# A change to a kernel

A Trainium2 kernel in raw Bass. Each change is traced through the code before it is run; then its result is given, and at the end why.

## The inputs

From the reference program:

~~~python
kernel_name = 'mk_decoder_preln_d1_seqx_r8_0a733c'
~~~

The reference program's inputs, by name, type and shape:

~~~text
x: float32 [32, 64, 512]
ctx_4096: float32 [32, 64, 512]
pos_BxS2: int32 [32, 64]
mask_BxSxS2_ik0: int32 [32, 64, 64]
L0_attn_w_q: float32 [512, 512]
L0_attn_w_k: float32 [512, 512]
L0_attn_w_v: float32 [512, 512]
L0_attn_w_o: float32 [512, 512]
L0_xattn_Wq: float32 [512, 4096]
L0_xattn_Wk: float32 [512, 1024]
L0_xattn_Wv: float32 [512, 1024]
L0_xattn_Wo: float32 [4096, 512]
L0_ffn_gate: float32 [8, 16]
L0_ffn_kernel: float32 [512, 512]
L0_ffn_bias: float32 [512]
L0_ffn_lora_A: float32 [16, 32, 512]
L0_ffn_lora_B: float32 [16, 512, 32]
L0_ffn_lora_A_shared: float32 [32, 512]
L0_ffn_lora_B_shared: float32 [512, 32]
~~~

## The kernel

This version passes the check below. Parts that the changes do not touch are left out, as marked.

~~~python
import numpy as np
import concourse.bass as bass
from concourse import mybir
F32 = mybir.dt.float32
F32R = mybir.dt.float32r
I32 = mybir.dt.int32
ALU = mybir.AluOpType
ACT = mybir.ActivationFunctionType
AX = mybir.AxisListType
P = 128
BATCH, SEQ, HIDDEN = 32, 64, 512
TOKENS = BATCH * SEQ
TILES = TOKENS // P
BLOCK = 512
NB = TOKENS // BLOCK
TPB = BLOCK // P
KC = HIDDEN // P
EPS = 1e-5
H1, D1 = 32, 16
HPG1 = P // D1
G1 = H1 // HPG1
QSETS, KSETS = 2, 4
# ... lines 23 to 28 left out
LB, NLORA, RANK = 8, 16, 32
NPC = P // RANK
NCH = NLORA // NPC
def need(engine, semaphore, value):
    if not isinstance(value, int) or value > 0:
        engine.wait_ge(semaphore, value)
# ... lines 35 to 38 left out
def product3(nc, out, chunks, before=lambda c: None):
    last = len(chunks) - 1
    for c, (lh, ll, rh, rl) in enumerate(chunks):
# ... lines 42 to 44 left out
        mm = nc.tensor.matmul(out, ll, rh, start=False, stop=(c == last))
    return mm
# ... lines 47 to 57 left out
class Memory:
    def __init__(self, nc, stack, prefix):
        self.nc, self.stack, self.prefix = nc, stack, prefix
    def sb(self, name, shape, dt=F32):
        return self.stack.enter_context(self.nc.sbuf_tensor(self.prefix + name, shape, dt))
    def ps(self, name, shape=(P, 512)):
        return self.stack.enter_context(self.nc.psum_tensor(self.prefix + name, list(shape), F32))
    def sem(self, name):
        return self.stack.enter_context(self.nc.semaphore(self.prefix + name))
class Norm:
# ... lines 68 to 74 left out
    def finish_vector(self, nc, dve):
# ... lines 76 to 79 left out
        nc.vector.tensor_scalar(self.sd[:, :], self.mv[:, :, 1], EPS, None, ALU.add).then_inc(self.var, 1)
        dve.wait_ge(self.root, self.index + 1)
        nc.vector.reciprocal(self.rstd[:, :], self.sd[:, :]).then_inc(self.norm, 1)
# ... lines 83 to 86 left out
    def apply(self, nc, out, t):
        return nc.vector.tensor_scalar(out, self.x[:, ds(t, 1), :].squeeze(1) if not isinstance(t, int) else self.x[:, t, :],
                                       self.mv[:, ds(t, 1), 0], self.rstd[:, ds(t, 1)], ALU.subtract, ALU.mult)
def transpose_chunks(nc, out, src, ident):
    for c in range(KC):
        tr = nc.tensor.transpose(out[:, c * P:(c + 1) * P], src[:, c * P:(c + 1) * P], ident[:, :])
    return tr
def norm_and_values(nc, stack_type, norm1, xt_hi, xt_lo, v1, ident, wv_dram):
    with stack_type() as stack:
# ... lines 96 to 101 left out
        ps_t = [m.ps(f"ps_t{u}") for u in range(2)]
        ps_v = [m.ps(f"ps_v{u}") for u in range(2)]
# ... lines 104 to 120 left out
        def _(act):
            norm1.finish_scalar(nc, act)
            def copy_values(n):
                need(act, v_done, n + 1)
                nc.scalar.activation(v1[:, ds(n, 1), :], ps_v[slot_of[0]][:, :].unsqueeze(1), ACT.Copy).then_inc(v_copied, 1)
            slot_of = [0]
            def body(n, u):
                need(act, transposed, n + 1)
                need(act, v_done, n - 1)
                nc.scalar.activation(t_hi[u][:, :, :], ps_t[u][:, :].rearrange("p (c n) -> p c n", c=KC), ACT.Copy)
                nc.scalar.activation(xt_hi[:, :, ds(n * P, P)], ps_t[u][:, :].rearrange("p (c n) -> p c n", c=KC), ACT.Copy).then_inc(all_hi, 1)
                slot_of[0] = 1 - u
                if isinstance(n, int) and n == 0:
                    act.wait_ge(w_in, 16)
                    nc.scalar.activation(wv_hi[:, :, :], wv_raw[:, :, :], ACT.Copy).then_inc(w_hi, 1)
# ... lines 136 to 141 left out
        def _(dve):
# ... lines 143 to 147 left out
            def body(n, u):
# ... lines 149 to 152 left out
                nc.vector.tensor_tensor(t_lo[u][:, :, :], ps_t[u][:, :].rearrange("p (c n) -> p c n", c=KC),
                                        t_hi[u][:, :, :], ALU.subtract).then_inc(tile_lo, 1)
                if isinstance(n, int) and n == 0:
                    dve.wait_ge(w_hi, 1)
                    nc.vector.tensor_tensor(wv_lo[:, :, :], wv_raw[:, :, :], wv_hi[:, :, :], ALU.subtract).then_inc(w_ready, 1)
# ... lines 158 to 175 left out
                transpose_chunks(nc, ps_t[u], xn[u], ident).then_inc(transposed, 1)
                if isinstance(n, int) and n == 1:
                    pe.wait_ge(w_ready, 1)
                if exists(n - 1, TILES):
                    values(n - 1, 1 - u)
            tiles(pe, body)
            values(TILES - 1, 1)
def self_attention(nc, stack_type, x, norm2, xt_hi, xt_lo, v1, ident, wq_dram, wk_dram, wo_dram, heads_dram):
    with stack_type() as stack:
        m = Memory(nc, stack, "p3_")
        SCALE = 1.0 / float(np.sqrt(np.float32(D1)))
        ITS = G1 * NB
        UNITS, UB = 4, BLOCK // SEQ // 4
        UNITS_ALL = ITS * UNITS
        BB = BLOCK // SEQ
        raw = {w: m.sb(f"raw_{w}", [P, KC, P]) for w in "qk"}
        w_hi = {w: m.sb(f"w{w}_hi", [P, KC, P], F32R) for w in "qk"}
        w_lo = {w: m.sb(f"w{w}_lo", [P, KC, P], F32R) for w in "qk"}
        wo_raw = m.sb("wo_raw", [P, HIDDEN])
        wo_hi, wo_lo = m.sb("wo_hi", [P, HIDDEN], F32R), m.sb("wo_lo", [P, HIDDEN], F32R)
        heads = m.sb("heads", [P, QSETS + KSETS])
        q_x = [m.sb(f"q_x{i}", [P, BB, QSETS, SEQ]) for i in range(2)]
        k_x = [m.sb(f"k_x{i}", [P, BB, KSETS, SEQ]) for i in range(2)]
# ... lines 199 to 213 stand in the diff
        ready = {w: m.sem(f"ready_{w}") for w in "qko"}
        heads_in, zeroed = m.sem("heads_in"), m.sem("zeroed")
# ... lines 216 to 222 stand in the diff
            return it // NB
        def block_of(it):
            return it % NB
        @block.sync
        def _(sp):
            sp.dma_start(heads[:, :], heads_dram).then_inc(heads_in, 16)
            for g in range(G1):
                need(sp, ready["q"], g)
                sp.dma_start(raw["q"][:, :, :], wq_dram[:, :, g * P:(g + 1) * P]).then_inc(raw_in["q"], 16)
                need(sp, ready["k"], g)
                sp.dma_start(raw["k"][:, :, :], wk_dram[:, :, g * P:(g + 1) * P]).then_inc(raw_in["k"], 16)
                need(sp, ready["o"], g)
                sp.dma_start(wo_raw[:, :], wo_dram[g * P:(g + 1) * P, :]).then_inc(raw_in["o"], 16)
        def split_hi(act, w, g, after, count):
            need(act, raw_in[w], (g + 1) * 16)
            need(act, after, count)
            dst, src = (wo_hi[:, :], wo_raw[:, :]) if w == "o" else (w_hi[w][:, :, :], raw[w][:, :, :])
            nc.scalar.activation(dst, src, ACT.Copy).then_inc(part_hi[w], 1)
        def split_lo(dve, w, g):
            need(dve, part_hi[w], g + 1)
            if w == "o":
                sub = nc.vector.tensor_tensor(wo_lo[:, :], wo_raw[:, :], wo_hi[:, :], ALU.subtract)
            else:
                sub = nc.vector.tensor_tensor(w_lo[w][:, :, :], raw[w][:, :, :], w_hi[w][:, :, :], ALU.subtract)
            sub.then_inc(ready[w], 1)
        @block.tensor
        def _(pe):
            def project(w, it):
                need(pe, ready[w], group_of(it) + 1)
                if w == "q":
                    need(pe, k_spread, it)
                else:
                    need(pe, q_spread, it + 1)
                tokens = slice(block_of(it) * BLOCK, (block_of(it) + 1) * BLOCK)
                product3(nc, ps_qk[:, :], [(w_hi[w][:, c, :], w_lo[w][:, c, :], xt_hi[:, c, tokens], xt_lo[:, c, tokens])
                                           for c in range(KC)]).then_inc(done[w], 1)
            def scores(n):
                it, u = n // UNITS, n % UNITS
                need(pe, q_spread, it + 1)
                need(pe, k_spread, it + 1)
                need(pe, s_shifted, n - 1)
                for r in range(UB):
                    b = u * UB + r
                    mm = nc.tensor.matmul(ps_s[n % 2][:, r * KSETS * SEQ:(r + 1) * KSETS * SEQ],
                                          q_x[it % 2][:, b, :, :].rearrange("p e q -> p (e q)"),
# ... lines 268 to 277 stand in the diff
                it, u = n // UNITS, n % UNITS
# ... lines 279 to 290 stand in the diff
                need(pe, out_lo, it + 1)
                need(pe, ready["o"], group_of(it) + 1)
                for t in tiles:
                    need(pe, y_added, it * TPB + t - 1)
                    product3(nc, ps_y[t % 2][:, :], [(o_hi[:, t * P:(t + 1) * P], o_lo[:, t * P:(t + 1) * P],
                                                      wo_hi[:, :], wo_lo[:, :])]).then_inc(y_done, 1)
            project("q", 0)
            project("k", 0)
            scores(0)
            scores(1)
            for n in range(UNITS_ALL):
                it, u = n // UNITS, n % UNITS
                more = it + 1 < ITS
                if u == 1 and more:
                    project("k", it + 1)
                if n + 2 < UNITS_ALL:
                    scores(n + 2)
                if u == 0 and more:
                    project("q", it + 1)
                turn(n)
                if u >= 2 and it > 0:
                    output(it - 1, (2 * u - 4, 2 * u - 3))
                if n > 0:
                    mix(n - 1)
            mix(UNITS_ALL - 1)
            output(ITS - 1, range(TPB))
        @block.scalar
        def _(act):
            def spread_q(it):
                need(act, done["q"], it + 1)
                need(act, s_done, (it - 1) * UNITS)
                for e in range(QSETS):
                    c = nc.scalar.activation(q_x[it % 2][:, :, e, :], ps_qk[:, :].rearrange("p (b q) -> p b q", q=SEQ), ACT.Copy,
                                             scale=heads[:, e:e + 1])
                c.then_inc(q_spread, 1)
            def spread_k(it):
                need(act, done["k"], it + 1)
                need(act, s_done, (it - 1) * UNITS)
                for j in range(KSETS):
                    c = nc.scalar.activation(k_x[it % 2][:, :, j, :], ps_qk[:, :].rearrange("p (b q) -> p b q", q=SEQ), ACT.Copy,
                                             scale=heads[:, QSETS + j:QSETS + j + 1])
# ... lines 332 to 347 stand in the diff
            act.wait_ge(heads_in, 16)
            spread_q(0)
            spread_k(0)
            exponentials(0)
            exponentials(1)
            for n in range(UNITS_ALL):
                it, u = n // UNITS, n % UNITS
                more = it + 1 < ITS
                if u == 1 and more:
                    spread_k(it + 1)
                if u == 1:
                    copy_turned(n)
                if n + 2 < UNITS_ALL:
                    exponentials(n + 2)
                if u == 0 and more:
                    spread_q(it + 1)
                if u != 1:
                    copy_turned(n)
                if u == 0 and it > 0:
                    outputs_hi(it - 1)
                if block_of(it) == NB - 2 and group_of(it) + 1 < G1:
                    if u == 2:
                        split_hi(act, "q", group_of(it) + 1, done["q"], it + 2)
                    if u == 3:
                        split_hi(act, "k", group_of(it) + 1, done["k"], it + 2)
                if u == 0 and block_of(it) == 1 and group_of(it) > 0:
                    split_hi(act, "o", group_of(it), y_done, (it - 1) * TPB)
            outputs_hi(ITS - 1)
        @block.vector
        def _(dve):
            def shift(n):
                sc = ps_s[n % 2][:, :].rearrange("p (j k) -> p j k", k=SEQ)
                need(dve, s_done, n + 1)
                nc.vector.tensor_reduce(mx[n % 2][:, :], sc, AX.X, ALU.max).then_inc(s_max, 1)
                need(dve, s_max, n + 1)
# ... lines 383 to 397 stand in the diff
                for r in range(2):
                    src = v1[r * SEQ:(r + 1) * SEQ, tiles, g * P:(g + 1) * P].rearrange("p t (c j d) -> p t c j d", j=2, d=D1)
                    for j in range(2):
                        dst = v_x[it % 2][j * SEQ:(j + 1) * SEQ, :, :, j * D1:(j + 1) * D1].rearrange("p (t r) c d -> p t r c d", r=2)
                        c = nc.vector.tensor_copy(dst[:, :, r, :, :], src[:, :, :, j, :])
                c.then_inc(v_ready, 1)
            def add(it, tiles):
                for t in tiles:
                    need(dve, y_done, it * TPB + t + 1)
                    need(dve, y_added, it * TPB + t)
                    xs = x[:, block_of(it) * TPB + t, :]
                    nc.vector.tensor_tensor(xs, ps_y[t % 2][:, :], xs, ALU.add).then_inc(y_added, 1)
                if group_of(it) == G1 - 1:
# ... lines 411 to 431 stand in the diff
                    place_values(it + 1)
                if block_of(it) == NB - 2 and u == 3 and group_of(it) + 1 < G1:
                    split_lo(dve, "q", group_of(it) + 1)
                if block_of(it) == NB - 1 and u == 0 and group_of(it) + 1 < G1:
# ... lines 436 to 454 stand in the diff
    return nc.vector.tensor_tensor(b[HALF:D2, :], ps[0:HALF, :], sin[0:HALF], ALU.mult)
def keys_and_values(nc, stack_type, x, norm1, ident, x_dram, ident_dram, pos_dram, table_dram, ctx_dram, wk_dram, wv_dram,
                    k_scr, v_scr, cos_scr, sin_scr):
    with stack_type() as stack:
        m = Memory(nc, stack, "p1_")
        NKV = KVH * D2
        NH = NKV // BLOCK
        cos_t, sin_t = m.sb("cos_t", [P, TOKENS]), m.sb("sin_t", [P, TOKENS])
        pos = m.sb("pos", [P, TILES], mybir.dt.uint32)
        rows = m.sb("rows", [P, TILES, 2 * D2])
        raw = {w: m.sb(f"raw_{w}", [P, KC, NKV]) for w in "kv"}
        w_hi = {w: m.sb(f"w{w}_hi", [P, KC, NKV], F32R) for w in "kv"}
        w_lo = {w: m.sb(f"w{w}_lo", [P, KC, NKV], F32R) for w in "kv"}
        c_raw = [raw["k"][:, :, 0:BLOCK]] + [raw["v"][:, :, 0:BLOCK]] * (NB - 1)
        c_hi, c_lo = ([m.sb(f"c_{part}{i}", [P, KC, BLOCK], F32R) for i in range(2)] for part in ("hi", "lo"))
        ra, rb = m.sb("ra", [P, BLOCK]), m.sb("rb", [P, BLOCK])
        k_out = [m.sb(f"k_out{i}", [P, BLOCK]) for i in range(2)]
        v_out = [m.sb(f"v_out{i}", [P, BLOCK]) for i in range(2)]
        ps_r = [m.ps(f"ps_r{i}") for i in range(2)]
        ps_k = [m.ps(f"ps_k{i}") for i in range(2)]
        ps_v = [m.ps(f"ps_v{i}") for i in range(2)]
        pos_in, id_in, row_in, row_turned, row_copied, tables_out = (
            m.sem(n) for n in ("pos_in", "id_in", "row_in", "row_turned", "row_copied", "tables_out"))
# ... lines 478 to 492 left out
        def _(sp):
            for c in range(KC):
                sp.dma_start(c_raw[0][:, c, :], ctx_dram[:, c, 0:BLOCK]).then_inc(c_in0[c], 16)
                sp.dma_start(raw["v"][:, c, 0:BLOCK], wv_dram[:, c, 0:BLOCK]).then_inc(v_raw_in[c], 16)
            sp.dma_start(ident[:, :], ident_dram).then_inc(id_in, 16)
            for c in range(KC):
                sp.dma_start(raw["v"][:, c, BLOCK:NKV], wv_dram[:, c, BLOCK:NKV]).then_inc(v_raw_in[KC + c], 16)
# ... lines 500 to 504 left out
            def store_tables(i):
                out, table = ((cos_scr, cos_t), (sin_scr, sin_t))[i % 2]
                cols = slice(i // 2 * BLOCK, (i // 2 + 1) * BLOCK)
# ... lines 508 to 524 left out
            def load_context(b):
                need(sp, c_ready, b * KC)
                sp.wait_ge(ready["v"], NH * KC)
                sp.dma_start(c_raw[b], ctx_dram[:, :, ds(b * BLOCK, BLOCK)]).then_inc(c_in, 16)
# ... lines 529 to 544 left out
        def _(pool):
# ... lines 546 to 549 left out
            def body(b):
                for i in range(KVH):
# ... lines 552 to 554 left out
                    nc.gpsimd.tensor_tensor(k_out[i % 2][:, :], ra[:, :], rb[:, :], ALU.add).then_inc(k_added, 1)
            blocks(lambda: body(0), body)
        @block.scalar
        def _(act):
            def context_hi(b, c):
                nc.scalar.activation(c_hi[b % 2][:, c, :], c_raw[b][:, c, :], ACT.Copy).then_inc(c_part, 1)
            def value_weights_hi(n):
                h, c = n // KC, n % KC
                act.wait_ge(v_raw_in[n], 16)
                cols = slice(h * BLOCK, (h + 1) * BLOCK)
                nc.scalar.activation(w_hi["v"][:, c, cols], raw["v"][:, c, cols], ACT.Copy).then_inc(part_hi["v"], 1)
            def key_weights_hi(i):
                act.wait_ge(k_raw_in[i // 2], 32)
                cols = slice(i * D2, (i + 1) * D2)
                nc.scalar.activation(w_hi["k"][:, :, cols], raw["k"][:, :, cols], ACT.Copy).then_inc(part_hi["k"], 1)
            def copy_values(b, i):
                need(act, v_done, b * KVH + i + 1)
                need(act, v_stored[i % 2], (b * (KVH // 2) + i // 2) * 16)
                nc.scalar.activation(v_out[i % 2][:, :], ps_v[i % 2][:, :], ACT.Copy).then_inc(v_copied, 1)
            def first():
# ... lines 575 to 583 left out
                for n in range(2 * NB):
                    act.wait_ge(row_turned, n + 1)
                    dst = (cos_t, sin_t)[n % 2]
                    nc.scalar.activation(dst[:, (n // 2) * BLOCK:(n // 2 + 1) * BLOCK], ps_r[n % 2][:, :], ACT.Copy).then_inc(row_copied, 1)
# ... lines 588 to 601 left out
        def _(dve):
            def context_lo(b, c):
                need(dve, c_part, b * KC + c + 1)
                nc.vector.tensor_tensor(c_lo[b % 2][:, c, :], c_raw[b][:, c, :], c_hi[b % 2][:, c, :], ALU.subtract).then_inc(c_ready, 1)
            def value_weights_lo(n):
                h, c = n // KC, n % KC
                dve.wait_ge(part_hi["v"], n + 1)
                cols = slice(h * BLOCK, (h + 1) * BLOCK)
                nc.vector.tensor_tensor(w_lo["v"][:, c, cols], raw["v"][:, c, cols], w_hi["v"][:, c, cols], ALU.subtract).then_inc(ready["v"], 1)
            def key_weights_lo(i):
                dve.wait_ge(part_hi["k"], i + 1)
                cols = slice(i * D2, (i + 1) * D2)
                nc.vector.tensor_tensor(w_lo["k"][:, :, cols], raw["k"][:, :, cols], w_hi["k"][:, :, cols], ALU.subtract).then_inc(ready["k"], 1)
            def rotate(b, i):
# ... lines 616 to 618 left out
                rotate_terms(nc, ps_k[i % 2], cos_t[:, ds(b * BLOCK, BLOCK)], sin_t[:, ds(b * BLOCK, BLOCK)], ra, rb).then_inc(k_terms, 1)
# ... lines 620 to 644 left out
        def _(pe):
# ... lines 646 to 650 left out
            def values(b, i, before=lambda c: None):
                need(pe, v_copied, b * KVH + i - 1)
                t, h = i % TPB, i // TPB
                tile, cols = slice(t * P, (t + 1) * P), slice(h * BLOCK, (h + 1) * BLOCK)
# ... lines 655 to 659 left out
            def first():
# ... lines 661 to 667 left out
                for n in range(2 * NB):
                    blk, part = n // 2, n % 2
                    need(pe, row_copied, n - 1)
                    for t in range(TPB):
                        tr = nc.tensor.transpose(ps_r[part][:, t * P:(t + 1) * P], rows[:, blk * TPB + t, part * D2:(part + 1) * D2], ident[:, :])
                    tr.then_inc(row_turned, 1)
# ... lines 674 to 681 left out
def cross_attention(nc, stack_type, x, norm2, norm3, xt_hi, xt_lo, cos_t, sin_t, bound, ident, mask_dram, cos_scr, sin_scr,
                    wq_dram, wo_dram, k_scr, v_scr):
    with stack_type() as stack:
        m = Memory(nc, stack, "p4_")
        SCALE = 1.0 / float(np.sqrt(np.float32(D2)))
        ITS, H = KVH * NB, HPG2
        UNITS, PAIR, UT = 4, 2, TPB // 2
        UB = UT * P // SEQ
# ... lines 690 to 693 left out
        k_t = m.sb("k_t", [P, 2, BLOCK + SEQ])
        v_in = m.sb("v_in", [P, BLOCK])
        v_hi, v_lo = m.sb("v_hi", [P, BLOCK], F32R), m.sb("v_lo", [P, BLOCK], F32R)
        q_rot = m.sb("q_rot", [P, H // PAIR, BLOCK // SEQ, PAIR, SEQ])
        ra, rb = m.sb("ra", [P, BLOCK]), m.sb("rb", [P, BLOCK])
        s = [m.sb(f"s{i}", [P, UB, SEQ]) for i in range(2)]
        p_both, pn_both = m.sb("p", [P, 2, UB, SEQ]), m.sb("pn", [P, 2, UB, SEQ])
        p, pn = ([both[:, i, :, :] for i in range(2)] for both in (p_both, pn_both))
        xn = [both[:, :, :, :].rearrange("p i b k -> p (i b k)") for both in (p_both, pn_both)]
        pt_hi = [m.sb(f"pt_hi{i}", [P, UT, PAIR, 2, SEQ], F32R) for i in range(2)]
        pt_lo = [m.sb(f"pt_lo{i}", [P, UT, PAIR, 2, SEQ], F32R) for i in range(2)]
        mx = [m.sb(f"mx{i}", [P, UB]) for i in range(2)]
        shift_by = [m.sb(f"shift{i}", [P, UB]) for i in range(2)]
        total = [m.sb(f"total{i}", [P, UB]) for i in range(2)]
        inv = [m.sb(f"inv{i}", [P, UB]) for i in range(2)]
        o_hi = [m.sb(f"o_hi{i}", [P, UT, PAIR, P], F32R) for i in range(2)]
        o_lo = [m.sb(f"o_lo{i}", [P, UT, PAIR, P], F32R) for i in range(2)]
        ps_q, ps_s, ps_p, ps_o = m.ps("ps_q"), m.ps("ps_s"), m.ps("ps_p"), m.ps("ps_o")
        ps_y = [m.ps(f"ps_y{t}") for t in range(TPB)]
# ... lines 713 to 720 left out
        p_exp, p_inv, p_norm, p_turned = (m.sem(n) for n in ("p_exp", "p_inv", "p_norm", "p_turned"))
        pt_part, pt_ready = m.sem("pt_part"), m.sem("pt_ready")
        pv_done, out_hi, out_lo, y_done, y_added = (m.sem(n) for n in ("pv_done", "out_hi", "out_lo", "y_done", "y_added"))
# ... lines 724 to 734 left out
        def turned(rows):
            return ps_p[rows, 0:UT * P].rearrange("p (t h q) -> p t h q", t=UT, h=PAIR)
        @block.sync
        def _(sp):
# ... lines 739 to 751 left out
            for r in range(2):
                sp.dma_start(bound[r * SEQ:(r + 1) * SEQ, :, :].bitcast(I32), mask_dram).then_inc(mask_in, 16)
# ... lines 754 to 759 left out
        def split_hi(act, w, g, h, after, count):
            need(act, raw_in[w][h % 2], (2 * g + h // 2 + 1) * 16)
            need(act, after, count)
            nc.scalar.activation(w_hi[w][h][:, :], raw[w][h % 2][:, :], ACT.Copy).then_inc(part_hi[w], 1)
        def split_lo(pool, w, g, h):
            need(pool, part_hi[w], 4 * g + h + 1)
            nc.gpsimd.tensor_tensor(w_lo[w][h][:, :], raw[w][h % 2][:, :], w_hi[w][h][:, :], ALU.subtract).then_inc(ready[w], 1)
# ... lines 767 to 778 left out
        def _(pe):
            def queries(g, b, it, h, before=lambda c: None):
                need(pe, ready["q"], 4 * g + h + 1)
                need(pe, q_terms, it * H + h)
                product3(nc, ps_q[:, :], [(w_hi["q"][h][:, c * P:(c + 1) * P], w_lo["q"][h][:, c * P:(c + 1) * P],
                                           xt_hi[:, c, ds(b * BLOCK, BLOCK)], xt_lo[:, c, ds(b * BLOCK, BLOCK)])
                                          for c in range(KC)], before).then_inc(q_done, 1)
            def scores(g, b, it, i):
                pair, first = i // 2, i % 2 * UB
# ... lines 788 to 790 left out
                for j in range(UB):
                    start = (first + j) * SEQ
                    mm = nc.tensor.matmul(ps_s[:, j * P:(j + 1) * P], q_rot[:, pair, first + j, :, :].rearrange("p h q -> p (h q)"),
                                          k_t[:, ds(it % 2, 1), start:start + P].squeeze(1), start=True, stop=True)
                mm.then_inc(s_done, 1)
            def turn(it, i):
                n = it * UNITS + i
                need(pe, p_norm, n + 1)
                need(pe, pt_ready, n)
                for t in range(UT):
                    tr = nc.tensor.transpose(ps_p[:, t * P:(t + 1) * P], pn[i % 2][:, 2 * t:2 * t + 2, :].rearrange("p b k -> p (b k)"),
                                             ident[:, :])
                tr.then_inc(p_turned, 1)
            def mix(it, i):
# ... lines 805 to 808 left out
                need(pe, out_lo, n)
                for t in range(UT):
                    tile = slice((i % 2 * UT + t) * P, (i % 2 * UT + t + 1) * P)
                    mm = product3(nc, ps_o[:, t * 2 * P:(t + 1) * 2 * P],
                                  [(v_hi[:, tile], v_lo[:, tile], pt_hi[i % 2][:, t, :, :, :].rearrange("p h b q -> p (h b q)"),
                                    pt_lo[i % 2][:, t, :, :, :].rearrange("p h b q -> p (h b q)"))])
                mm.then_inc(pv_done, 1)
            def output(g, it, i):
                n, first = it * UNITS + i, i // 2 * PAIR
                need(pe, out_lo, n + 1)
                need(pe, ready["o"], 4 * g + first + PAIR)
                for t in range(UT):
# ... lines 821 to 823 left out
                    for j in range(PAIR):
                        h = first + j
                        oh, ol = o_hi[i % 2][:, t, j, :], o_lo[i % 2][:, t, j, :]
                        nc.tensor.matmul(ps_y[tile][:, :], oh, w_hi["o"][h][:, :], start=(h == 0), stop=False)
                        nc.tensor.matmul(ps_y[tile][:, :], oh, w_lo["o"][h][:, :], start=False, stop=False)
                        mm = nc.tensor.matmul(ps_y[tile][:, :], ol, w_hi["o"][h][:, :], start=False, stop=(h == H - 1))
                    mm.then_inc(y_done, 1)
            def body(g, b):
                it = g * NB + b
                for i in range(UNITS):
                    gq, bq, itq, hq = ahead(g, b, i, QUERIES)
                    if exists(itq, ITS):
                        queries(gq, bq, itq, hq)
                    g1, b1, it1, i1 = ahead(g, b, i, 1)
                    if exists(it1, ITS):
# ... lines 839 to 842 left out
                    elif exists(it - 1, ITS):
# ... lines 844 to 858 left out
            output(KVH - 1, ITS - 1, UNITS - 1)
        @block.scalar
        def _(act):
            def load_kv(g, b, it):
                need(act, k_in, it * 16)
                need(act, s_done, (it - 1) * UNITS)
                act.dma_start(k_t[:, ds(it % 2, 1), 0:BLOCK], k_scr[ds(g, 1), ds(b, 1), :, :].rearrange("g b p n -> p (g b) n")).then_inc(k_in, 16)
                need(act, v_loaded, it * 16)
                need(act, v_ready, it)
                act.dma_start(v_in[:, :].unsqueeze(1), v_scr[ds(g, 1), ds(b, 1), :, :, :].rearrange("g b p t d -> p (g b) (t d)")).then_inc(v_loaded, 16)
            def values_hi(it):
                need(act, v_loaded, (it + 1) * 16)
                need(act, pv_done, it * UNITS)
                nc.scalar.activation(v_hi[:, :], v_in[:, :], ACT.Copy).then_inc(v_part, 1)
            def exponentials(it, i):
                n = it * UNITS + i
                need(act, s_shift, n + 1)
                need(act, p_norm, n - 1)
                for j in range(UB):
                    e = nc.scalar.activation(p[i % 2][:, j, :], s[i % 2][:, j, :], ACT.Exp, bias=shift_by[i % 2][:, j:j + 1],
                                             scale=SCALE, accum_out=total[i % 2][:, j:j + 1])
                e.then_inc(p_exp, 1)
            def turned_hi(it, i):
                n = it * UNITS + i
                need(act, p_turned, n + 1)
                need(act, pv_done, n - 1)
                for r in range(2):
                    rows = slice(r * SEQ, (r + 1) * SEQ)
                    c = nc.scalar.activation(pt_hi[i % 2][rows, :, :, r, :], turned(rows), ACT.Copy)
                c.then_inc(pt_part, 1)
            def outputs_hi(it, i):
                n = it * UNITS + i
                need(act, pv_done, n + 1)
                need(act, y_done, (n - 1) * UT)
                nc.scalar.activation(o_hi[i % 2].rearrange("p t h n -> p (t h n)"), ps_o[:, :], ACT.Copy).then_inc(out_hi, 1)
            def body(g, b):
                it = g * NB + b
                for i in range(UNITS):
                    if i > 0:
                        outputs_hi(it, i - 1)
                    else:
                        if exists(it - 1, ITS):
# ... lines 901 to 907 left out
                    if i == 1 and exists(it + 1, ITS):
                        load_kv(*ahead(g, b, UNITS - 1, 1)[:3])
                    _, _, it1, i1 = ahead(g, b, i, 1)
                    if exists(it1, ITS):
# ... lines 912 to 914 left out
            for b, weights in enumerate((("q0", "q1"), (), ("q2", "q3"), ("o0", "o1"))):
                for w, h in weights:
                    split_hi(act, w, 0, int(h), q_done, 0)
                for t in range(b * TPB, (b + 1) * TPB):
                    need(act, transposed, t + 1)
                    nc.scalar.activation(xt_hi[:, :, t * P:(t + 1) * P], ps_t[t % 2][:, :].rearrange("p (c n) -> p c n", c=KC),
                                         ACT.Copy).then_inc(all_hi, 1)
# ... lines 922 to 926 left out
            outputs_hi(ITS - 1, UNITS - 1)
        @block.vector
        def _(dve):
            def maxima(b, it, i):
                n = it * UNITS + i
                sc = ps_s[:, :].rearrange("p (j k) -> p j k", j=UB)
                need(dve, s_done, n + 1)
                need(dve, p_exp, n - 1)
                nc.vector.tensor_tensor(s[i % 2][:, :, :], sc[:, :, 0:SEQ], bound[:, ds(b * (BLOCK // SEQ) + i % 2 * UB, UB), :],
                                        ALU.min).then_inc(s_bound, 1)
                need(dve, s_bound, n + 1)
                nc.vector.tensor_reduce(mx[i % 2][:, :], s[i % 2][:, :, :], AX.X, ALU.max).then_inc(s_max, 1)
                need(dve, s_max, n + 1)
                nc.vector.tensor_scalar(shift_by[i % 2][:, :], mx[i % 2][:, :], -SCALE, None, ALU.mult).then_inc(s_shift, 1)
            def invert(it, i):
                need(dve, p_exp, it * UNITS + i + 1)
                nc.vector.reciprocal(inv[i % 2][:, :], total[i % 2][:, :]).then_inc(p_inv, 1)
            def rotate(b, it, h):
# ... lines 945 to 947 left out
                rotate_terms(nc, ps_q, cos_t[:, ds(b * BLOCK, BLOCK)], sin_t[:, ds(b * BLOCK, BLOCK)], ra, rb).then_inc(q_terms, 1)
            def turned_lo(it, i):
                need(dve, pt_part, it * UNITS + i + 1)
                for r in range(2):
                    rows = slice(r * SEQ, (r + 1) * SEQ)
                    d = nc.vector.tensor_tensor(pt_lo[i % 2][rows, :, :, r, :], turned(rows),
                                                pt_hi[i % 2][rows, :, :, r, :], ALU.subtract)
                d.then_inc(pt_ready, 1)
            def outputs_lo(it, i):
                need(dve, out_hi, it * UNITS + i + 1)
                nc.vector.tensor_tensor(o_lo[i % 2].rearrange("p t h n -> p (t h n)"), ps_o[:, :],
                                        o_hi[i % 2].rearrange("p t h n -> p (t h n)"), ALU.subtract).then_inc(out_lo, 1)
            def add(g, b, it, tile):
# ... lines 961 to 963 left out
                nc.vector.tensor_tensor(xs, ps_y[tile][:, :].unsqueeze(1), xs, ALU.add).then_inc(y_added, 1)
# ... lines 965 to 967 left out
            def body(g, b):
                it = g * NB + b
                before = (g - 1 if is_first(b) else g, NB - 1 if is_first(b) else b - 1, it - 1)
                for i in range(UNITS):
                    if i > 0:
                        outputs_lo(it, i - 1)
                    elif exists(it - 1, ITS):
                        outputs_lo(it - 1, UNITS - 1)
                    invert(it, i)
                    if i < 2 and exists(it - 1, ITS):
                        add(*before, i * UT)
                    _, bq, itq, hq = ahead(g, b, i, QUERIES)
                    if exists(itq, ITS):
# ... lines 981 to 983 left out
                    if exists(it1, ITS):
                        maxima(b1, it1, i1)
                    if i < 2 and exists(it - 1, ITS):
                        add(*before, i * UT + 1)
# ... lines 988 to 992 left out
            for b in range(NB):
                for t in range(b * TPB, (b + 1) * TPB):
# ... lines 995 to 997 left out
                    nc.vector.tensor_tensor(xt_lo[:, :, t * P:(t + 1) * P], ps_t[t % 2][:, :].rearrange("p (c n) -> p c n", c=KC),
                                            xt_hi[:, :, t * P:(t + 1) * P], ALU.subtract).then_inc(all_lo, 1)
# ... lines 1000 to 1003 left out
                if b == 2:
                    dve.wait_ge(mask_in, 32)
                    nc.vector.tensor_scalar(bound[:, :, :], bound[:, :, :].bitcast(I32), 0, OPEN, ALU.not_equal, ALU.mult).then_inc(masked, 1)
                    dve.wait_ge(masked, 1)
                    nc.vector.tensor_scalar(bound[:, :, :], bound[:, :, :], MASKED, None, ALU.add).then_inc(masked, 1)
# ... lines 1009 to 1012 left out
            outputs_lo(ITS - 1, UNITS - 1)
            for tile in range(TPB):
                add(KVH - 1, NB - 1, ITS - 1, tile)
        @block.gpsimd
        def _(pool):
            def normalise_p(it, i):
                n = it * UNITS + i
                need(pool, p_inv, n + 1)
                need(pool, p_turned, n - 1)
                nc.gpsimd.tensor_tensor(pn[i % 2][:, :, :], p[i % 2][:, :, :], inv[i % 2][:, :].unsqueeze(2).broadcast_to([P, UB, SEQ]),
                                        ALU.mult).then_inc(p_norm, 1)
            def add_terms(it, h):
                need(pool, q_terms, it * H + h + 1)
                need(pool, s_done, (it - 1) * UNITS + h // 2 * 2 + 2)
                nc.gpsimd.tensor_tensor(q_rot[:, h // PAIR, :, h % PAIR, :], ra[:, :].rearrange("p (b q) -> p b q", q=SEQ),
                                        rb[:, :].rearrange("p (b q) -> p b q", q=SEQ), ALU.add).then_inc(q_added, 1)
            def values_lo(it):
                need(pool, v_part, it + 1)
                nc.gpsimd.tensor_tensor(v_lo[:, :], v_in[:, :], v_hi[:, :], ALU.subtract).then_inc(v_ready, 1)
            def body(g, b):
                it = g * NB + b
                for i in range(UNITS):
                    normalise_p(it, i)
# ... lines 1036 to 1040 left out
                    if exists(itq, ITS):
# ... lines 1042 to 1044 left out
            nc.gpsimd.memset(k_t[:, :, BLOCK:BLOCK + SEQ], 0.0).then_inc(zeroed, 1)
            for part in (*pt_hi, *pt_lo):
                nc.gpsimd.memset(part.rearrange("p t h b q -> p (t h b q)").bitcast(F32), 0.0).then_inc(zeroed, 1)
            for w, h in (("q", 0), ("q", 1), ("add", 0), ("q", 2), ("q", 3), ("add", 1), ("o", 0), ("o", 1), ("add", 2), ("o", 2), ("o", 3)):
                if w == "add":
# ... lines 1050 to 1053 left out
def lora_linear(nc, stack_type, x, norm3, ident, gate_dram, eye_dram, la_dram, lb_dram, as_dram, bs_dram, w_dram, bias_dram, out_dram):
    with stack_type() as stack:
# ... lines 1056 to 1077 left out
        ps_t = [m.ps(f"ps_t{u}") for u in range(2)]
        ps_y = [m.ps(f"ps_y{u}") for u in range(2)]
        ps_r = m.ps("ps_r")
        ps_a = [m.ps(f"ps_a{i}") for i in range(2)]
# ... lines 1082 to 1100 left out
        def _(sp):
            for k in range(NPC):
                sp.dma_start(gate[k * RANK:(k + 1) * RANK, :, :], gate_dram[k, :, :].unsqueeze(0).broadcast_to([RANK, NCH, LB])).then_inc(loads["pick"], 16)
# ... lines 1104 to 1109 left out
            sp.dma_start(bias[:, :], bias_dram.broadcast_to([P, HIDDEN])).then_inc(loads["w"], 16)
            def body(n, q):
                for u in range(GT):
                    t = n * GT + u
                    need(sp, y_biased, t + 1)
                    sp.dma_start(out_dram[:, ds(t, 1), :], yb[u][:, :].unsqueeze(1)).then_inc(stored[u], 16)
# ... lines 1116 to 1119 left out
        def _(pool):
# ... lines 1121 to 1123 left out
            def body(n, q):
                for u in range(GT):
# ... lines 1126 to 1128 left out
                    nc.gpsimd.tensor_tensor(yb[u][:, :], y[u][:, :], bias[:, :], ALU.add).then_inc(y_biased, 1)
            groups(pool, body)
        @block.scalar
        def _(act):
            norm3.finish_scalar(nc, act)
            for c in range(KC):
                act.wait_ge(a_done, c + 1)
                nc.scalar.activation(a_all[:, c, :], ps_a[c % 2][:, 0:LB * RANK], ACT.Copy).then_inc(a_copied, 1)
            act.wait_ge(loads["w"], 32)
            nc.scalar.activation(w_hi[:, :, :], w_raw[:, :, :], ACT.Copy).then_inc(w_part, 1)
            act.wait_ge(zeroed, 6)
            act.wait_ge(loads["shared"], 32)
            nc.scalar.activation(a_hi[:, :, RANK:2 * RANK], as_raw[:, :, :], ACT.Copy).then_inc(shared_hi, 1)
            for q in range(2):
                nc.scalar.activation(b_hi[q][RANK:2 * RANK, :], bs_raw[RANK:2 * RANK, :], ACT.Copy).then_inc(shared_hi, 1)
            act.wait_ge(bm_done, 1)
            for b in range(NPC):
                nc.scalar.activation(b_raw[:, b, :], ps_y[0][b * RANK:(b + 1) * RANK, :], ACT.Copy).then_inc(b_copied, 1)
            def rank_parts(n):
                need(act, r_done, n + 1)
                need(act, y_done, n * GT)
                nc.scalar.activation(r_hi[:, :], ps_r[:, 0:GTOK], ACT.Copy).then_inc(rank_hi, 1)
            def body(n, q):
                for u in range(GT):
# ... lines 1153 to 1155 left out
                    nc.scalar.activation(t_hi[q][:, :, u * P:(u + 1) * P], ps_t[u][:, :].rearrange("p (c n) -> p c n", c=KC), ACT.Copy).then_inc(tile_hi, 1)
                need(act, r_done, n)
                nc.scalar.activation(a_hi[:, :, 0:RANK], a_all[:, :, ds(n * RANK, RANK)], ACT.Copy).then_inc(ag_hi, 1)
                need(act, y_done, (n - 1) * GT)
                nc.scalar.activation(b_hi[q][0:RANK, :].unsqueeze(1), b_raw[:, ds(n, 1), :], ACT.Copy).then_inc(bg_hi, 1)
# ... lines 1161 to 1167 left out
        def _(dve):
# ... lines 1169 to 1175 left out
            for k in range(NCH):
                nc.vector.tensor_tensor(pick[:, k, :, :], gate[:, k, :].unsqueeze(2).broadcast_to([P, LB, RANK]),
                                        eye[:, :].unsqueeze(1).broadcast_to([P, LB, RANK]), ALU.mult).then_inc(picked, 1)
# ... lines 1179 to 1181 left out
            nc.vector.tensor_tensor(w_lo[:, :, :], w_raw[:, :, :], w_hi[:, :, :], ALU.subtract).then_inc(w_ready, 1)
            dve.wait_ge(zeroed, 6)
            dve.wait_ge(shared_hi, 3)
            nc.vector.tensor_tensor(a_lo[:, :, RANK:2 * RANK], as_raw[:, :, :], a_hi[:, :, RANK:2 * RANK], ALU.subtract).then_inc(shared_ready, 1)
            for q in range(2):
                nc.vector.tensor_tensor(b_lo[q][RANK:2 * RANK, :], bs_raw[RANK:2 * RANK, :], b_hi[q][RANK:2 * RANK, :],
                                        ALU.subtract).then_inc(shared_ready, 1)
# ... lines 1189 to 1191 left out
            def rank_parts(n):
                need(dve, rank_hi, n + 1)
                nc.vector.tensor_tensor(r_lo[:, :], ps_r[:, 0:GTOK], r_hi[:, :], ALU.subtract).then_inc(rank_lo, 1)
            def add(n):
                for u in range(GT):
# ... lines 1197 to 1199 left out
                    nc.vector.tensor_tensor(y[u][:, :].unsqueeze(1), ps_y[u][:, :].unsqueeze(1), x[:, ds(t, 1), :], ALU.add).then_inc(y_added, 1)
            def body(n, q):
# ... lines 1202 to 1204 left out
                for u in range(GT):
                    t = n * GT + u
                    need(dve, tile_hi, t + 1)
                    nc.vector.tensor_tensor(t_lo[q][:, :, u * P:(u + 1) * P], ps_t[u][:, :].rearrange("p (c n) -> p c n", c=KC),
                                            t_hi[q][:, :, u * P:(u + 1) * P], ALU.subtract).then_inc(tile_lo, 1)
                need(dve, ag_hi, n + 1)
                nc.vector.tensor_tensor(a_lo[:, :, 0:RANK], a_all[:, :, ds(n * RANK, RANK)], a_hi[:, :, 0:RANK], ALU.subtract).then_inc(ag_ready, 1)
                need(dve, bg_hi, n + 1)
                nc.vector.tensor_tensor(b_lo[q][0:RANK, :].unsqueeze(1), b_raw[:, ds(n, 1), :], b_hi[q][0:RANK, :].unsqueeze(1),
                                        ALU.subtract).then_inc(bg_ready, 1)
                if exists(n - 1, LB):
                    rank_parts(n - 1)
                    add(n - 1)
            groups(dve, body)
            rank_parts(LB - 1)
            add(LB - 1)
        @block.tensor
        def _(pe):
# ... lines 1223 to 1228 left out
            for c in range(KC):
                need(pe, a_copied, c - 1)
                for k in range(NCH):
                    mm = nc.tensor.matmul(ps_a[c % 2][:, 0:LB * RANK], la[:, k, c * P:(c + 1) * P],
                                          pick[:, k, :, :].rearrange("p b r -> p (b r)"), start=(k == 0), stop=(k == NCH - 1))
                mm.then_inc(a_done, 1)
# ... lines 1235 to 1237 left out
            for half in range(LB // NPC):
                for k in range(NCH):
                    mm = nc.tensor.matmul(ps_y[half][:, :], pick[:, k, half * NPC:(half + 1) * NPC, :].rearrange("p b r -> p (b r)"),
                                          lb[:, k, :], start=(k == 0), stop=(k == NCH - 1))
                mm.then_inc(bm_done, 1)
# ... lines 1243 to 1275 left out
def decoder_layer(nc, stack_type, x, ctx, pos, mask, wq1, wk1, wv1, wo1, wq2, wk2, wv2, wo2, gate, wf, bias, la, lb, las, lbs,
# ... lines 1277 to 1279 left out
    with stack_type() as stack:
        m = Memory(nc, stack, "")
        k_scr = nc.dram_tensor("k_scratch", (KVH, NB, P, BLOCK), F32, kind="Internal").ap()
# ... lines 1283 to 1298 left out
        with stack_type() as inner:
            mi = Memory(nc, inner, "b_")
            cos_t, sin_t = mi.sb("cos_t", [P, TOKENS]), mi.sb("sin_t", [P, TOKENS])
            bound = mi.sb("bound", [P, BATCH, SEQ])
            xt_hi, xt_lo = mi.sb("xt_hi", [P, KC, TOKENS], F32R), mi.sb("xt_lo", [P, KC, TOKENS], F32R)
            cross_attention(nc, stack_type, xs, norm2, norm3, xt_hi, xt_lo, cos_t, sin_t, bound, ident,
                            mask.rearrange("(b q) k -> q b k", q=SEQ), cos_scr, sin_scr, wq2.rearrange(by_chunk, p=P), wo2, k_scr, v_scr)
# ... lines 1306 to 1312 left out
def kernel(**inputs):
# ... lines 1314 to 1317 left out
    arrays = {
# ... lines 1319 to 1321 left out
        "mask": a["mask_BxSxS2_ik0"].reshape(TOKENS, SEQ),
# ... lines 1323 to 1330 left out
        "heads_c": np.repeat(np.concatenate([np.repeat(np.eye(QSETS, dtype=np.float32), KSETS, axis=0),
                                             np.tile(np.eye(KSETS, dtype=np.float32), (QSETS, 1))], axis=1), D1, axis=0),
# ... lines 1333 to 1347 left out
    return r.results[0]["out"].reshape(BATCH, SEQ, HIDDEN)
~~~

## The check

Each version is built for the chip and then run in the instruction-level simulator with its race detector on. The run must end, and the outputs must be finite and agree with the reference within bounds. A version can fail by a data race, a semaphore race, a deadlock, NaN or inf, wrong values, a read of memory that it has not written, or a refusal by the build. The simulator fills memory that was never written with NaN and refuses most reads of bytes that still belong to an earlier tile. The race detector takes semaphore waits and drains, with what follows from them, as order. Queue order serves between TensorE's matmuls and transposes, except in the row-tile case below; on another engine it does not order a compute instruction's write after an earlier compute instruction's read, whatever the distance. It also counts as data races, when nothing orders them, two engines on one PSUM bank and 32-partition quadrant, reads included; two matmuls from different row tiles of one tiling mode into one bank and quadrant; and two Pool instructions in which different Q7 cores both read or both write the same 16 partitions, the cores being counted from each operand's start partition. A wait on an engine's compute instruction covers its earlier compute instructions. Most reads of SBUF or PSUM bytes last written under another tensor's name are refused, padding included.

## Change 1, to the kernel above

~~~diff
--- before.py
+++ after.py
@@ -199,15 +199,14 @@
         v_x = [m.sb(f"v_x{i}", [P, BB, HPG1 // 2, 2 * D1]) for i in range(2)]
         s = [m.sb(f"s{i}", [P, UB * KSETS, SEQ]) for i in range(2)]
         p = [m.sb(f"p{i}", [P, UB * KSETS, SEQ]) for i in range(2)]
-        pn = [m.sb(f"pn{i}", [P, UB * KSETS, SEQ]) for i in range(2)]
         pt = [m.sb(f"pt{i}", [P, UB * KSETS // 2, P]) for i in range(2)]
         mx = [m.sb(f"mx{i}", [P, UB * KSETS]) for i in range(2)]
-        total = [m.sb(f"total{i}", [P, UB * KSETS]) for i in range(2)]
-        inv = [m.sb(f"inv{i}", [P, UB * KSETS]) for i in range(2)]
+        ones = m.sb("ones", [P, 2 * D1])
+        inv, o_n = m.sb("inv", [P, BLOCK]), m.sb("o_n", [P, BLOCK])
         o_hi, o_lo = m.sb("o_hi", [P, BLOCK], F32R), m.sb("o_lo", [P, BLOCK], F32R)
         ps_qk, ps_o = m.ps("ps_qk"), m.ps("ps_o")
         ps_s = [m.ps(f"ps_s{i}") for i in range(2)]
-        ps_p = [m.ps(f"ps_p{i}") for i in range(2)]
+        ps_p, ps_d = m.ps("ps_p"), m.ps("ps_d")
         ps_y = [m.ps(f"ps_y{i}") for i in range(2)]
         raw_in = {w: m.sem(f"raw_in_{w}") for w in "qko"}
         part_hi = {w: m.sem(f"part_hi_{w}") for w in "qko"}
@@ -216,7 +215,8 @@
         done = {"q": m.sem("q_done"), "k": m.sem("k_done")}
         q_spread, k_spread = m.sem("q_spread"), m.sem("k_spread")
         s_done, s_max, s_shifted = m.sem("s_done"), m.sem("s_max"), m.sem("s_shifted")
-        p_exp, p_sum, p_inv, p_norm, p_turned, pt_copied = (m.sem(n) for n in ("p_exp", "p_sum", "p_inv", "p_norm", "p_turned", "pt_copied"))
+        p_exp, p_turned, pt_copied = (m.sem(n) for n in ("p_exp", "p_turned", "pt_copied"))
+        ones_ready, o_inv, o_norm = m.sem("ones_ready"), m.sem("o_inv"), m.sem("o_norm")
         v_ready, pv_done, out_hi, out_lo, y_done, y_added = (m.sem(n) for n in ("v_ready", "pv_done", "out_hi", "out_lo", "y_done", "y_added"))
         block = stack.enter_context(nc.Block())
         def group_of(it):
@@ -268,10 +268,10 @@
                                           k_x[it % 2][:, b, :, :].rearrange("p j k -> p (j k)"), start=True, stop=True)
                 mm.then_inc(s_done, 1)
             def turn(n):
-                need(pe, p_norm, n + 1)
-                need(pe, pt_copied, n - 1)
+                need(pe, p_exp, n + 1)
+                need(pe, pt_copied, n)
                 for i in range(UB * KSETS // 2):
-                    tr = nc.tensor.transpose(ps_p[n % 2][:, i * P:(i + 1) * P], pn[n % 2][:, 2 * i:2 * i + 2, :].rearrange("p j k -> p (j k)"),
+                    tr = nc.tensor.transpose(ps_p[:, i * P:(i + 1) * P], p[n % 2][:, 2 * i:2 * i + 2, :].rearrange("p j k -> p (j k)"),
                                              ident[:, :])
                 tr.then_inc(p_turned, 1)
             def mix(n):
@@ -279,12 +279,17 @@
                 need(pe, pt_copied, n + 1)
                 if u == 0:
                     need(pe, v_ready, it + 1)
-                    need(pe, out_lo, it)
+                    need(pe, o_norm, it)
+                    pe.wait_ge(ones_ready, 1)
                 for r in range(UB):
                     b = u * UB + r
                     for c in range(HPG1 // 2):
                         half, e = c % (KSETS // 2), c // (KSETS // 2)
-                        mm = nc.tensor.matmul(ps_o[c * 2 * D1:(c + 1) * 2 * D1, b * SEQ:(b + 1) * SEQ], v_x[it % 2][:, b, c, :],
+                        nc.tensor.matmul(ps_o[c * 2 * D1:(c + 1) * 2 * D1, b * SEQ:(b + 1) * SEQ], v_x[it % 2][:, b, c, :],
+                                         pt[n % 2][:, r * KSETS // 2 + half, e * SEQ:(e + 1) * SEQ], start=True, stop=True)
+                    for c in range(HPG1 // 2):
+                        half, e = c % (KSETS // 2), c // (KSETS // 2)
+                        mm = nc.tensor.matmul(ps_d[c * 2 * D1:(c + 1) * 2 * D1, b * SEQ:(b + 1) * SEQ], ones[:, :],
                                               pt[n % 2][:, r * KSETS // 2 + half, e * SEQ:(e + 1) * SEQ], start=True, stop=True)
                 mm.then_inc(pv_done, 1)
             def output(it, tiles):
@@ -332,16 +337,16 @@
                 c.then_inc(k_spread, 1)
             def exponentials(n):
                 need(act, s_shifted, n + 1)
-                need(act, p_norm, n - 1)
+                need(act, p_turned, n - 1)
                 nc.scalar.activation(p[n % 2][:, :, :], s[n % 2][:, :, :], ACT.Exp, scale=SCALE).then_inc(p_exp, 1)
             def copy_turned(n):
                 need(act, p_turned, n + 1)
                 need(act, pv_done, n - 1)
-                nc.scalar.activation(pt[n % 2].rearrange("p i q -> p (i q)"), ps_p[n % 2][:, :], ACT.Copy).then_inc(pt_copied, 1)
+                nc.scalar.activation(pt[n % 2].rearrange("p i q -> p (i q)"), ps_p[:, :], ACT.Copy).then_inc(pt_copied, 1)
             def outputs_hi(it):
-                need(act, pv_done, (it + 1) * UNITS)
+                need(act, o_norm, it + 1)
                 need(act, y_done, it * TPB)
-                nc.scalar.activation(o_hi[:, :], ps_o[:, :], ACT.Copy).then_inc(out_hi, 1)
+                nc.scalar.activation(o_hi[:, :], o_n[:, :], ACT.Copy).then_inc(out_hi, 1)
             split_hi(act, "q", 0, done["q"], 0)
             split_hi(act, "k", 0, done["k"], 0)
             split_hi(act, "o", 0, y_done, 0)
@@ -383,15 +388,15 @@
                 need(dve, p_exp, n - 1)
                 nc.vector.tensor_tensor(s[n % 2][:, :, :], sc, mx[n % 2][:, :].unsqueeze(2).broadcast_to([P, UB * KSETS, SEQ]),
                                         ALU.subtract).then_inc(s_shifted, 1)
-            def invert(n):
-                need(dve, p_exp, n + 1)
-                nc.vector.tensor_reduce(total[n % 2][:, :], p[n % 2][:, :, :], AX.X, ALU.add).then_inc(p_sum, 1)
-                need(dve, p_sum, n + 1)
-                need(dve, p_norm, n - 1)
-                nc.vector.reciprocal(inv[n % 2][:, :], total[n % 2][:, :]).then_inc(p_inv, 1)
+            def normalise(it):
+                need(dve, pv_done, (it + 1) * UNITS)
+                need(dve, out_lo, it)
+                nc.vector.reciprocal(inv[:, :], ps_d[:, :]).then_inc(o_inv, 1)
+                need(dve, o_inv, it + 1)
+                nc.vector.tensor_tensor(o_n[:, :], ps_o[:, :], inv[:, :], ALU.mult).then_inc(o_norm, 1)
             def outputs_lo(it):
                 need(dve, out_hi, it + 1)
-                nc.vector.tensor_tensor(o_lo[:, :], ps_o[:, :], o_hi[:, :], ALU.subtract).then_inc(out_lo, 1)
+                nc.vector.tensor_tensor(o_lo[:, :], o_n[:, :], o_hi[:, :], ALU.subtract).then_inc(out_lo, 1)
             def place_values(it):
                 g, tiles = group_of(it), slice(block_of(it) * TPB, (block_of(it) + 1) * TPB)
                 need(dve, pv_done, (it - 1) * UNITS)
@@ -411,21 +416,24 @@
                     for t in tiles:
                         need(dve, y_added, it * TPB + t + 1)
                         norm2.collect(nc, block_of(it) * TPB + t)
+            for c in range(2):
+                nc.vector.memset(ones[c * SEQ:(c + 1) * SEQ, (1 - c) * D1:(2 - c) * D1], 0.0)
+                one = nc.vector.memset(ones[c * SEQ:(c + 1) * SEQ, c * D1:(c + 1) * D1], 1.0)
+            one.then_inc(ones_ready, 1)
             for w in "qko":
                 split_lo(dve, w, 0)
             dve.wait_ge(zeroed, 2)
             place_values(0)
             shift(0)
             shift(1)
-            invert(0)
             for n in range(UNITS_ALL):
                 it, u = n // UNITS, n % UNITS
-                if n + 1 < UNITS_ALL:
-                    invert(n + 1)
                 if u == 1 and it > 0:
                     outputs_lo(it - 1)
                 if n + 2 < UNITS_ALL:
                     shift(n + 2)
+                if u == 0 and it > 0:
+                    normalise(it - 1)
                 if u >= 2 and it > 0:
                     add(it - 1, (2 * u - 4, 2 * u - 3))
                 if u == 3 and it + 1 < ITS:
@@ -436,19 +444,13 @@
                     split_lo(dve, "k", group_of(it) + 1)
                 if u == 0 and block_of(it) == 1 and group_of(it) > 0:
                     split_lo(dve, "o", group_of(it))
+            normalise(ITS - 1)
             outputs_lo(ITS - 1)
             add(ITS - 1, range(TPB))
         @block.gpsimd
         def _(pool):
-            def normalise_p(n):
-                need(pool, p_inv, n + 1)
-                need(pool, p_turned, n - 1)
-                nc.gpsimd.tensor_tensor(pn[n % 2][:, :, :], p[n % 2][:, :, :], inv[n % 2][:, :].unsqueeze(2).broadcast_to([P, UB * KSETS, SEQ]),
-                                        ALU.mult).then_inc(p_norm, 1)
             for buffer in v_x:
                 nc.gpsimd.memset(buffer[:, :, :, :], 0.0).then_inc(zeroed, 1)
-            for n in range(UNITS_ALL):
-                normalise_p(n)
 def rotate_terms(nc, ps, cos, sin, a, b):
     nc.vector.tensor_tensor(a[:, :], ps[:, :], cos, ALU.mult)
     nc.vector.tensor_tensor(b[0:HALF, :], ps[HALF:D2, :], sin[HALF:D2], ALU.mult)
~~~

### Trace

1. The diff, hunk by hunk.
 - Buffers: `pn`, `total` and the paired `inv` go. `ones` [128,32], `inv` [128,512] and `o_n` [128,512] arrive. `ps_p` becomes one bank and `ps_d` is new.
 - Semaphores: `p_sum`, `p_inv`, `p_norm` go. `ones_ready`, `o_inv`, `o_norm` arrive.
 - `turn`: reads `p`, writes the single `ps_p`, waits `p_exp` n+1 and `pt_copied` n.
 - `mix`: waits `o_norm` and `ones_ready`, and adds four matmuls into `ps_d` per batch.
 - ACT: `exponentials` waits `p_turned` n-1, `copy_turned` reads `ps_p`, `outputs_hi` reads `o_n` after `o_norm`.
 - DVE: `invert` becomes `normalise`, `outputs_lo` reads `o_n`, memsets fill `ones`, and the calls move.
 - Pool: the normalising loop goes, leaving the two memsets.

2. Sizes. UB = 512/64/4 = 2, HPG1 = 8, G1 = 4, ITS = 16, UNITS_ALL = 64. Banks: `ps_qk`, `ps_o`, `ps_s` ×2, `ps_p`, `ps_d`, `ps_y` ×2 make 8, which fills PSUM exactly. SBUF per partition: 4096 + 64 + 64 = 4224 bytes removed, 128 + 2048 + 2048 = 4224 added. The semaphore count is unchanged at three out, three in.

3. Is `ones` fully written and correctly laid out? c=0 writes rows 0:64, columns 16:32 to 0 and columns 0:16 to 1. c=1 writes rows 64:128, columns 0:16 to 0 and 16:32 to 1. All 128×32 elements are written under this name. `one.then_inc(ones_ready, 1)` sits on the last memset, whose completion covers the earlier three, and the PE has `pe.wait_ge(ones_ready, 1)` before the first use. The memsets wait on nothing, so that wait always ends.

4. Is the algebra right? `p` has partitions (e,q) and columns (r,j,k). The transpose of sets 2i, 2i+1 gives `pt` rows (j,k), columns (e,q). `v_x` is block diagonal: rows `j*SEQ` pair with columns `j*D1`. Thus `ps_o` row c*32+j*16+d is the sum over k of p times v, and `ps_d` at the same place is the sum over k of p with the same `half`, `e` and columns. Each quotient is the softmax-weighted value. The row maximum was subtracted, so each sum is at least about 1 and the reciprocal is finite.

5. Are the new matmuls legal and is `ps_d` complete? K is 128, M is 32, N is 64, fp32 on both sides, output partitions 0, 32, 64, 96: the geometry of the `ps_o` matmuls. Only one row tile is used. Each has `start=True, stop=True`. By the Trainium skill's PSUM page a `first_mm` clears bits over the bank and quadrant but not the data, so earlier column groups survive, and nothing accumulates. Four units × two batches × 64 columns fill 512 columns, and c fills 128 partitions, before `pv_done` reaches (it+1)*4. The increment is on the last `ps_d` matmul, and the skill says matmuls complete in program order, so it covers `ps_o` too.

6. Does the single `ps_p` bank race or block? `turn(n)` waits `pt_copied` n, so `copy_turned(n-1)` has finished reading. `copy_turned(n)` waits `p_turned` n+1, hence no overlap between PE and ACT. n=0: no wait. n=1: waits `copy_turned(0)`, issued in ACT trip 0 after `exponentials(2)`, which needs `turn(0)` and `shift(2)`; those need `exponentials(0)`, which ACT issues earlier, and `scores(2)`, which PE issues before `turn(0)`. n=63: waits 63 copies, the last in ACT trip 62, with no exponentials ahead of it since 64 is out of range. No cycle.

7. Is `p` overwritten early? Its only reader now is `turn`. `exponentials(n+2)` waits `p_turned` n+1, that is `turn(n)` on the same slot. In trip u=0 PE does `scores(n+2)`, `project("q")`, `turn(n)`; the projection needs `k_spread` it+1, given one iteration earlier. So ACT, standing in `exponentials(n+2)` before `spread_q`, is not needed by anything ahead of `turn(n)`. In trip u=1 PE's `project("k")` needs `spread_q` from ACT's trip u=0, and ACT copies `turn(n)` after `spread_k`: each supplier comes earlier in its queue.

8. Removed waits: did `shift` lean on `invert`? `shift` has its own `need(dve, p_exp, n - 1)` for `s`. `mx[n%2]` is rewritten after `s_done` n+1, and `scores(n)` waited for `s_shifted` n-1, so the earlier read by `shift(n-2)` is ordered. `place_values` has its own `pv_done` wait. Nothing rested on the removed chain.

9. `normalise` on DVE. The reciprocal writes `inv`, `need(dve, o_inv, it + 1)` precedes the multiply, so the same-engine read after write has a semaphore. The rewrite of `inv` and `o_n` next iteration waits `out_lo` it; `outputs_lo(it-1)` waited `out_hi`, which waited `o_norm`, so the old multiply and the reads of `o_n` by ACT and DVE are all done. The multiply takes one PSUM and one SBUF operand, which is legal. It reads `ps_o` and `ps_d` after `pv_done`.

10. Can PE overwrite `ps_o` or `ps_d` during it? `mix` at u=0 waits `o_norm` it. For it=1 (n=4): DVE trip 4 does `shift(6)` then `normalise(0)`, waiting `pv_done` 4, the count after `mix(3)` in PE trip 4. `mix(4)` comes in PE trip 5 and waits `o_norm` 1. That closes the bank hazard as well.

11. Deadlock around outputs. it=1: ACT trip 4 ends with `outputs_hi(0)` waiting `o_norm` 1; DVE trip 5 does `outputs_lo(0)` waiting `out_hi` 1, then `shift(7)`; PE trip 6 does `output(0, (0, 1))` waiting `out_lo` 1. `mix(3)` needs only `pt_copied` 4 from ACT trip 3. Group change: ACT's split of "o" follows `outputs_hi`, and DVE's follows `normalise`, both already supplied. At the end: `mix(63)`, `normalise(15)` on `pv_done` 64, `outputs_hi(15)` on `o_norm` 16 and `y_done` 60, `outputs_lo(15)`, then `output(15)`. It drains.

12. Do the `o_hi` and `o_lo` overwrites remain ordered? `outputs_hi(it)` keeps `need(act, y_done, it * TPB)`, and `outputs_lo` follows it by `out_hi`, so PE reads of both are finished.

13. Weighing. No fault was found in space, operands, arithmetic or order. The riskiest new access is the next `mix` writing `ps_o` and `ps_d` while DVE divides; `need(pe, o_norm, it)` closes it. The forecast is that the version passes, with a small remainder for left-out lines.

Verdict before the run: it passes the check (chance of passing: 94 in 100).

### Result

The version passed the check. It also gave the right result on a Trainium2 chip.

## Why change 1 passed

A near version failed with a data race:

~~~text
RaceCondition: Serialization hazard (Pool instruction with Q7 core 0 writing SBUF partitions 64-79 then Pool instruction with Q7 core 4 writing SBUF partitions 64-79): the earlier instruction is Pool instruction #74 and engine Pool is only synchronized with Pool instructions through #70 when the current instruction issues; two Q7 cores both reading, or both writing, the same 16 SBUF partitions at the same time can corrupt data and hang the Pool engine (seen on trn2 hardware). Make the Pool engine wait for the earlier instruction's completion before it issues the current one.
Earlier instruction:
[cut]
~~~

From that version to this one:

~~~diff
--- before.py
+++ after.py
@@ -417,4 +417,8 @@
                         need(dve, y_added, it * TPB + t + 1)
                         norm2.collect(nc, block_of(it) * TPB + t)
+            for c in range(2):
+                nc.vector.memset(ones[c * SEQ:(c + 1) * SEQ, (1 - c) * D1:(2 - c) * D1], 0.0)
+                one = nc.vector.memset(ones[c * SEQ:(c + 1) * SEQ, c * D1:(c + 1) * D1], 1.0)
+            one.then_inc(ones_ready, 1)
             for w in "qko":
                 split_lo(dve, w, 0)
@@ -446,8 +450,4 @@
         @block.gpsimd
         def _(pool):
-            for c in range(2):
-                nc.gpsimd.memset(ones[c * SEQ:(c + 1) * SEQ, (1 - c) * D1:(2 - c) * D1], 0.0)
-                one = nc.gpsimd.memset(ones[c * SEQ:(c + 1) * SEQ, c * D1:(c + 1) * D1], 1.0)
-            one.then_inc(ones_ready, 1)
             for buffer in v_x:
                 nc.gpsimd.memset(buffer[:, :, :, :], 0.0).then_inc(zeroed, 1)
~~~

The easiest place to break was the filling of `ones`. Its halves start at partitions 0 and 64, and the Pool block still clears `v_x` with `nc.gpsimd.memset(buffer[:, :, :, :], 0.0)`, which starts at partition 0.

The near version filled `ones` with `nc.gpsimd.memset` just ahead of those clears. Pool cores count from each operand's start partition. The `c` = 1 memsets therefore put core 0 on partitions 64-79, and a `v_x` clear puts core 4 there. The message names these cores and partitions, with the earlier instruction #74 and Pool synchronized only through #70. The tensor names are cut, but in the near version's Pool block only a `c` = 1 memset of `ones` starts at partition 64, and only a `v_x` clear reaches partitions 64-79 from partition 0. `ones_ready` made PE wait, not Pool.

Here `one = nc.vector.memset(...)` does the fill, so only the two `v_x` clears remain in this Pool block, both starting at partition 0 with the same cores on the same partitions. The deciding rule comes from the message and the stated check. The Trainium skill's GPSIMD page adds that consecutive Pool instructions are no barrier between cores.

For the result itself, `need(pe, o_norm, it)` keeps the next `mix` off `ps_o` and `ps_d` while DVE divides, and `pe.wait_ge(ones_ready, 1)` orders the fill before use.

The trace in hindsight. The forecast was right. Recounted: 4224 bytes out and in per partition, eight banks, three semaphores each way, 64 units, and `outputs_hi(15)` on `o_norm` 16 and `y_done` 60. Steps 9 and 10 close the division, and step 3 closes the coverage and readiness of `ones`. The gap is the engine choice: step 3 never asked why the half-partition memsets stand on DVE, and step 13 ranked only the `ps_o` and `ps_d` overwrite. The pass settles, in the checker, the queue-order argument of steps 6, 7 and 11. Step 13 leaves a remainder for left-out lines; no step's closing rests on them.

To carry over. When small constant fills that start at a nonzero partition are added beside full-height Pool memsets, check which engine runs them: on Pool, count the cores from each operand's start partition and look for a wait on Pool itself, since a semaphore for the consumer does not separate them.
